# A change to a kernel

A Trainium2 kernel in raw Bass. Each change is traced through the code before it is run; then its result is given, and at the end why.

## The inputs

From the reference program:

~~~python
kernel_name = 'mk_seq_postln_d1_jaxref_r4_0fdc2e'
_drawn_inputs = setup_inputs
def setup_inputs(seed: int=0):
    np.random.seed(seed)
    _w = jnp.asarray
    def _L0_attn_setup():
        import jax, jax.numpy as jnp
        import numpy as np
        LN_EPS = 1e-05
        def _phi(x):
            return jax.nn.elu(x) + 1.0
        key = jax.random.key(seed)
        ks = jax.random.split(key, 5)
        B, N, D = (4, 2048, 256)
        s = 1.0 / np.sqrt(D)
        return {'H': jax.random.normal(ks[0], (B, N, D), dtype=jnp.float32), 'W_qkv': jax.random.normal(ks[1], (3 * D, D), dtype=jnp.float32) * s, 'b_qkv': jax.random.normal(ks[2], (3 * D,), dtype=jnp.float32) * 0.01, 'W_proj': jax.random.normal(ks[3], (D, D), dtype=jnp.float32) * s, 'b_proj': jax.random.normal(ks[4], (D,), dtype=jnp.float32) * 0.01, 'gamma': jnp.ones((D,), dtype=jnp.float32), 'beta': jnp.zeros((D,), dtype=jnp.float32)}
    _L0_attn_in = _L0_attn_setup()
    def _L0_ffn_setup():
        import jax, jax.numpy as jnp
        import numpy as np
        B, S, H = (4, 512, 256)
        E = 8
        GS = 2
        NG = E // GS
        F = int(H * 4 * (2.0 / 3.0))
        key = jax.random.key(seed)
        ks = jax.random.split(key, 7)
        sc_h = 1.0 / np.sqrt(H)
        sc_f = 1.0 / np.sqrt(F)
        return {'x': jax.random.normal(ks[0], (B, S, H), dtype=jnp.float32), 'Wr': jax.random.normal(ks[1], (H, E), dtype=jnp.float32) * sc_h, 'br': jnp.zeros((E,), dtype=jnp.float32), 'W_up': jax.random.normal(ks[2], (NG, H, F), dtype=jnp.float32) * sc_h, 'b_up': jax.random.normal(ks[3], (NG, F), dtype=jnp.float32) * 0.01, 'W_down': jax.random.normal(ks[4], (E, F, H), dtype=jnp.float32) * sc_f, 'b_down': jax.random.normal(ks[5], (E, H), dtype=jnp.float32) * 0.01}
    _L0_ffn_in = _L0_ffn_setup()
    _d = {'L0_attn_H': _L0_attn_in['H'], 'L0_attn_W_qkv': _L0_attn_in['W_qkv'], 'L0_attn_b_qkv': _L0_attn_in['b_qkv'], 'L0_attn_W_proj': _L0_attn_in['W_proj'], 'L0_attn_b_proj': _L0_attn_in['b_proj'], 'L0_attn_gamma': _L0_attn_in['gamma'], 'L0_attn_beta': _L0_attn_in['beta'], 'L0_ffn_Wr': _L0_ffn_in['Wr'], 'L0_ffn_br': _L0_ffn_in['br'], 'L0_ffn_W_up': _L0_ffn_in['W_up'], 'L0_ffn_b_up': _L0_ffn_in['b_up'], 'L0_ffn_W_down': _L0_ffn_in['W_down'], 'L0_ffn_b_down': _L0_ffn_in['b_down']}
    _x0 = _d['L0_attn_H']
    _d['L0_attn_H'] = jax.random.normal(jax.random.fold_in(jax.random.key(seed), 1), (1, 4096, 256), dtype=_x0.dtype)
    del _x0
    return _d
def setup_inputs(seed=0):
    import zlib
    import numpy as np
    out = dict(_drawn_inputs(seed))
    spreads = {'L0_attn_gamma': (1.0, 0.2), 'L0_attn_beta': (0.0, 0.1), 'L0_ffn_br': (0.0, 0.1)}
    factors = {'L0_ffn_b_up': 25.214, 'L0_ffn_b_down': 8.0}
    for name, (base, spread) in spreads.items():
        noise = np.random.default_rng([zlib.crc32(name.encode()), seed]).standard_normal(out[name].shape)
        drawn = base * np.exp(spread * noise) if base else spread * noise
        out[name] = jnp.asarray(drawn.astype(out[name].dtype))
    for name, factor in factors.items():
        out[name] = (out[name] * factor).astype(out[name].dtype)
    return out
~~~

## The kernel

This version passes the check below. Parts that the changes do not touch are left out, as marked.

~~~python
from contextlib import ExitStack
import numpy as np
import concourse.bass as bass
from concourse import mybir
P = 128
ALU = mybir.AluOpType
ACT = mybir.ActivationFunctionType
AX = mybir.AxisListType
F32 = mybir.dt.float32
BF16 = mybir.dt.bfloat16
I32 = mybir.dt.int32
N = 4096
D = 256
C = D // P
HEADS = 16
HD = D // HEADS
HH = HEADS // C
TB = 4
BLK = TB * P
NT = N // P
NB = NT // TB
E = 8
GS = 2
G = E // GS
F = int(D * 4 * (2.0 / 3.0))
FT = -(-F // P)
FR = F - (FT - 1) * P
KSEL = N // E
KT = KSEL // P
EPS = 1e-5
ROW = D + E
HC = D + 2
CH = 2 * P
NCH = N // CH
BITS = 30
RB = 2
ROUNDS = BITS // RB
CAND = (1 << RB) - 1
C_ID, C_HEAD, C_SAME, C_BEFORE, C_IOTA = (P * i for i in range(5))
C_HEAD8 = 5 * P
C_FOUR = C_HEAD8 + HH
C_TILE = C_FOUR + KT
C_PART = C_TILE + NT
C_HALF = C_PART + 1
C_EPS = C_HALF + TB
C_NEG = C_EPS + TB
C_ALL = C_NEG + TB
R_BK, R_BP, R_GAMMA, R_BETA = (D * i for i in range(4))
R_BR = 4 * D
R_ALL = R_BR + E
PER = N // 2 // P
HALF = PER // TB
def constants():
    p = np.arange(P)
    c = np.zeros((P, C_ALL), np.float32)
    c[:, C_ID:C_ID + P] = np.eye(P)
    c[:, C_HEAD:C_HEAD + P] = p[:, None] // HD == p // HD
    c[:, C_SAME:C_SAME + P] = p[:, None] % E == p % E
    c[:, C_BEFORE:C_BEFORE + P] = (p[:, None] % E == p % E) & (p[:, None] < p)
    c[:, C_IOTA:C_IOTA + P] = p
    c[:, C_HEAD8:C_HEAD8 + HH] = p[:, None] // HD == np.arange(HH)
    c[:, C_FOUR:C_FOUR + KT] = np.arange(KT)
    c[:, C_TILE:C_TILE + NT] = np.arange(NT)
    c[:, C_PART] = p
    c[:, C_HALF:C_HALF + TB] = -0.5
    c[:, C_EPS:C_EPS + TB] = EPS
    c[:, C_NEG:C_NEG + TB] = -1.0
    steps = [j << (BITS - RB * (r + 1)) for r in range(ROUNDS) for j in range(1, CAND + 1)]
    return c, np.tile(np.array(steps, np.int32), (P, 1))
def build(nc, x, xt, xtq, wqkv, bq, bv, wp, rows, wr, wup, bup, wdn, cst, steps, out):
    with ExitStack() as ctx:
        def sb(name, shape, dt=F32):
            return ctx.enter_context(nc.sbuf_tensor(name, shape, dt))
        def sem(name):
            return ctx.enter_context(nc.semaphore(name))
        table = nc.dram_tensor("table", [N, ROW], F32, kind="Internal").ap()
        ysum = nc.dram_tensor("ysum", [N, D], F32, kind="Internal").ap()
        ps = ctx.enter_context(nc.psum_tensor("ps", [P, 8, 512], F32))
        cs = sb("cs", [P, C_ALL])
        stp = sb("stp", [P, ROUNDS * CAND], I32)
        rw = sb("rw", [P, R_ALL])
        wqkv_s = sb("wqkv_s", [P, C, 3 * D])
        wp_s = sb("wp_s", [P, C, D])
        wr_s = sb("wr_s", [P, C, E])
# ... lines 85 to 87 left out
        h_all = sb("h_all", [P, NT, HC])
        ht_all = sb("ht_all", [P, C, N])
# ... lines 90 to 101 left out
        den = sb("den", [P, TB, HEADS])
        rden = sb("rden", [P, TB, HEADS])
        att = sb("att", [P, TB, D])
        att_t = sb("att_t", [P, TB, C, P])
        zb = sb("zb", [P, TB, D])
        zn = sb("zn", [P, 2, D])
        st = sb("st", [P, 2, 6])
        mv = sb("mv", [P, TB, 2])
        mv2 = sb("mv2", [P, TB, 2])
        ve = sb("ve", [P, TB])
        ve2 = sb("ve2", [P, TB])
        rstd = sb("rstd", [P, TB])
        rstd2 = sb("rstd2", [P, TB])
        xx = sb("xx", [P, 2, D])
        xb = sb("xb", [P, TB, D])
        us = sb("us", [P, TB, D])
        x1 = sb("x1", [P, TB, D])
        x1t = sb("x1t", [P, TB, C, P])
        lg = sb("lg", [P, NT, E])
        mx = sb("mx", [P, NT])
        sm = sb("sm", [P, NT])
# ... lines 123 to 160 left out
        s_keyw = sem("s_keyw")
        s_wts = sem("s_wts")
        s_ring = [sem(f"s_ring{i}") for i in range(2)]
        s_h = [sem(f"s_h{i}") for i in range(2)]
        s_ht = [sem(f"s_ht{i}") for i in range(2)]
        s_ones = sem("s_ones")
        s_kmm = sem("s_kmm")
        s_kx = sem("s_kx")
# ... lines 169 to 171 left out
        s_khmm = sem("s_khmm")
# ... lines 173 to 177 left out
        s_qmm = sem("s_qmm")
        s_qact = sem("s_qact")
        s_qread = sem("s_qread")
        s_q = sem("s_q")
        s_amm = sem("s_amm")
        s_den = sem("s_den")
        s_att = sem("s_att")
        s_attin = [sem(f"s_attin{i}") for i in range(2)]
        s_attmm = sem("s_attmm")
        s_attt = sem("s_attt")
        s_zmm = sem("s_zmm")
        s_zb = sem("s_zb")
        s_st = sem("s_st")
        s_st2 = sem("s_st2")
        s_mv = sem("s_mv")
        s_ve = sem("s_ve")
        s_rs = sem("s_rs")
        s_xx = sem("s_xx")
        s_xb = sem("s_xb")
        s_zn = sem("s_zn")
        s_us = sem("s_us")
        s_mv2 = sem("s_mv2")
        s_ve2 = sem("s_ve2")
        s_rs2 = sem("s_rs2")
        s_x1 = sem("s_x1")
        s_x1out = sem("s_x1out")
        s_x1free = sem("s_x1free")
        s_x1mm = sem("s_x1mm")
        s_x1t = sem("s_x1t")
        s_lmm = sem("s_lmm")
        s_lg = sem("s_lg")
        s_soft = sem("s_soft")
# ... lines 210 to 249 left out
        ident = cs[:, C_ID:C_ID + P]
# ... lines 251 to 255 left out
        xtq_t = xtq.rearrange("(c p) n -> p c n", p=P)
        block = ctx.enter_context(nc.Block())
        def pair_steps(eng, step):
            for j in range(4):
                step(0, j, "first")
            with eng.Fori(1, NB // 2 - 1) as i:
                for j in range(4):
                    step(i, j, "loop")
            for j in range(4):
                step(NB // 2 - 1, j, "last")
            for j in range(2):
                step(NB // 2, j, "drain")
        def tile_steps(eng, step):
            for kind, begin, end in (("attend", 0, HALF), ("begin", HALF, HALF + 1), ("both", HALF + 1, NB - 1),
                                     ("attended", NB - 1, NB), ("rows", NB, NB + HALF - 1),
                                     ("last", NB + HALF - 1, NB + HALF), ("drain", NB + HALF, NB + HALF + 1)):
                if end - begin == 1:
                    for t in range(TB):
                        step(begin, t, kind)
                else:
                    with eng.Fori(begin, end) as n:
                        for t in range(TB):
                            step(n, t, kind)
        def attends(kind):
            return kind in ("attend", "begin", "both", "attended")
        def prefetches(kind):
            return kind in ("attend", "begin", "both")
        def has_row(kind, t, lag):
            return {"attend": False, "begin": t >= lag, "drain": t < lag}.get(kind, True)
        def stand(eng, semaphore, value):
            eng.wait_ge(semaphore, value)
            eng.sem_inc(s_stood, 1)
        def has(kind, t, lag):
            return {"first": t >= lag, "drain": t < lag}.get(kind, True)
        @block.sync
        def _(sp):
            sp.dma_start(wqkv_s[:, :, D:2 * D], wqkv.rearrange("(c p) e -> p c e", p=P)[:, :, D:2 * D]).then_inc(s_keyw, 16)
            sp.dma_start(rw[:], rows).then_inc(s_keyw, 16)
            def load_block(i, half):
                b = 2 * i + half
                cols = bass.ds(b * BLK, BLK)
                sp.dma_start(ht_ring[:, half], xt_t[:, :, cols]).then_inc(s_ring[half], 16)
                sp.dma_start(h_all[:, bass.ds(b * TB, TB), 0:D], x_t[:, bass.ds(b * TB, TB), :]).then_inc(s_h[half], 16)
            load_block(0, 0)
            load_block(0, 1)
            sp.dma_start(cs[:], cst).then_inc(s_wts, 16)
            sp.dma_start(stp[:], steps).then_inc(s_wts, 16)
            for half in (0, 1):
                sp.dma_start(wqkv_s[:, :, 2 * D * half:2 * D * half + D],
                             wqkv.rearrange("(c p) e -> p c e", p=P)[:, :, 2 * D * half:2 * D * half + D]).then_inc(s_wts, 16)
            sp.dma_start(wp_s[:], wp.rearrange("(c p) e -> p c e", p=P)).then_inc(s_wts, 16)
            sp.dma_start(wr_s[:], wr.rearrange("(c p) e -> p c e", p=P)).then_inc(s_wts, 16)
            sp.dma_start(bq_s[:], bq).then_inc(s_wts, 16)
            sp.dma_start(bv_s[:], bv).then_inc(s_wts, 16)
            sp.dma_start(bup_s[:], bup).then_inc(s_wts, 16)
            with sp.Fori(1, NB // 2) as i:
                for half in range(2):
                    stand(sp, s_kmm, 4 * i + (2 * half - 2))
                    stand(sp, s_h[half], 16 * i)
                    load_block(i, half)
            with sp.Fori(0, NB // 2) as i:
                for half in range(2):
                    cols = bass.ds((2 * i + half) * BLK, BLK)
                    sp.dma_start(ht_all[:, :, cols], xtq_t[:, :, cols]).then_inc(s_ht[half], 16)
                    stand(sp, s_ht[half], 16 * i + 16)
            def load_up(g):
                sp.dma_start(wup_s[:], wup[bass.ds(g, 1)].rearrange("g (c p) f -> p (g c) f", p=P)).then_inc(s_wup, 16)
            def load_down(e):
                full = (FT - 1) * P
                sp.dma_start(wdn_s[:, 0:FT - 1, :],
                             wdn[bass.ds(e, 1), 0:full, :].rearrange("g (f p) d -> p (g f) d", p=P)).then_inc(s_wdn, 16)
                sp.dma_start(wdn_s[0:FR + 1, FT - 1:FT, :],
                             wdn[bass.ds(e, 1), full:F + 1, :].rearrange("g p d -> p g d")).then_inc(s_wdn, 16)
            load_up(0)
            load_down(0)
            def store_tile(n, t):
                stand(sp, s_x1, TB * n + (t + 1))
                tile = TB * n + t
                sp.dma_start(table_t[:, bass.ds(tile, 1), 0:D], x1[:, t:t + 1, :]).then_inc(s_x1out, 16)
                sp.dma_start(ysum_t[:, bass.ds(tile, 1), :], x1[:, t:t + 1, :]).then_inc(s_x1out, 16)
                stand(sp, s_x1out, 32 * TB * n + 32 * (t + 1))
                sp.sem_inc(s_x1free, 1)
# ... lines 338 to 367 left out
        def _(pe):
            def keys(i, j, kind):
# ... lines 370 to 380 left out
                if has(kind, j, 2):
                    back = j - 2
                    pe.wait_ge(s_key, 4 * i + (back + 1))
                    if j % 2 == 0:
                        if j == 0:
                            pe.wait_ge(s_h[1], 16 * i)
                        else:
                            pe.wait_ge(s_h[0], 16 * i + 16)
                    for u in range(2):
                        for c in range(C):
                            begins = kind == "first" and back == 0 and u == 0
                            ends_ = kind == "drain" and j == 1 and u == 1
                            mm = pe.matmul(ps[:, 2 + c, 0:HC], key[:, back % 4, u, c * P:(c + 1) * P],
                                           h_all[:, bass.ds(i * 8 + (2 * back + u), 1), :].rearrange("p a h -> p (a h)"),
                                           start=begins, stop=ends_, skip_group_check=True)
                    mm.then_inc(s_khmm, 1)
            pe.wait_ge(s_keyw, 32)
            pe.wait_ge(s_ones, 1)
            pair_steps(pe, keys)
            pe.wait_ge(s_wts, 16 * 9)
            pe.wait_ge(s_kh, 2)
            for c in range(C):
                for h in range(C):
                    pe.transpose(ps[:, 4, h * D + c * P:h * D + (c + 1) * P], kh[:, c, h * P:(h + 1) * P], ident)
# ... lines 405 to 412 left out
                              start=(h == 0), stop=False)
                mm = pe.matmul(ps[:, 6, half], k1row[:, half], bv_s[:, half], start=False, stop=True)
            mm.then_inc(s_kvmm, 1)
            pe.wait_ge(s_ht[0], 16 * (NB // 2))
            pe.wait_ge(s_ht[1], 16 * (NB // 2))
            def queries(n, m):
                for c in range(C):
                    mm = pe.matmul(ps[:, m, :], wqkv_s[:, c, m * P:(m + 1) * P], ht_all[:, c, bass.ds(n * BLK, BLK)],
                                   start=(c == 0), stop=(c == C - 1))
                mm.then_inc(s_qmm, 1)
            def tokens(n, t, kind):
                row = TB * (n - HALF) + t
                if attends(kind):
                    if t == 0:
                        pe.wait_ge(s_q, C * n + C)
                    pe.wait_ge(s_att, TB * n + (t + 1))
                    for c in range(C):
                        mm = pe.matmul(ps[:, 2 + t % 2, c * (P + HH):(c + 1) * (P + HH)], qt[:, c, t * P:(t + 1) * P],
                                       kvk[:, c, :], start=True, stop=True)
                    mm.then_inc(s_amm, 1)
                if has_row(kind, t, 1):
                    pe.wait_ge(s_attt, row)
                    pe.wait_ge(s_zb, row)
                    for c in range(C):
                        mm = pe.matmul(ps[:, 5 + (t - 1) % 2, 0:D], att_t[:, (t - 1) % TB, c, :], wp_s[:, c, :],
                                       start=(c == 0), stop=(c == C - 1))
                    mm.then_inc(s_zmm, 1)
                if has_row(kind, t, 4):
                    pe.wait_ge(s_x1t, row - 3)
                    for c in range(C):
                        mm = pe.matmul(ps[:, 7, D:D + E], x1t[:, t, c, :], wr_s[:, c, :], start=(c == 0), stop=(c == C - 1))
                    mm.then_inc(s_lmm, 1)
                if prefetches(kind) and t < C:
                    pe.wait_ge(s_qread, C * n + (t + 1))
                    queries(n + 1, t)
                if has_row(kind, t, 0):
                    pe.wait_ge(s_attin[t % 2], 32 * (n - HALF) + 16 * (t // 2 + 1))
                    for c in range(C):
                        mm = pe.transpose(ps[:, 4, c * P:(c + 1) * P], att[:, t, c * P:(c + 1) * P], ident)
                    mm.then_inc(s_attmm, 1)
                if has_row(kind, t, 3):
                    pe.wait_ge(s_x1, row - 2)
                    if has_row(kind, t, 4):
                        pe.wait_ge(s_lg, row - 3)
                    for c in range(C):
                        mm = pe.transpose(ps[:, 7, c * P:(c + 1) * P], x1[:, (t - 3) % TB, c * P:(c + 1) * P], ident)
                    mm.then_inc(s_x1mm, 1)
            for m in range(C):
                queries(0, m)
            pe.wait_ge(s_kv, 1)
            tile_steps(pe, tokens)
            pe.wait_ge(s_prob, 1)
            for h in range(2):
                mm = pe.transpose(ps[:, 0, h * P:(h + 1) * P], prob[:, h * NCH:(h + 1) * NCH, :].rearrange("p i e -> p (i e)"), ident)
            mm.then_inc(s_svmm, 1)
            with pe.Fori(0, ROUNDS) as r:
                pe.wait_ge(s_cnt, r + 1)
                pe.matmul(ps[:, 1, 0:CAND], cs[:, C_SAME:C_SAME + P], cnt[:], start=True, stop=True).then_inc(s_tot, 1)
            pe.wait_ge(s_sel, 1)
            pe.matmul(ps[:, 1, 0:1], cs[:, C_SAME:C_SAME + P], ends[:, 0:1], start=True, stop=True)
            pe.matmul(ps[:, 1, 1:2], cs[:, C_BEFORE:C_BEFORE + P], scan[:, CH - 1:CH], start=True, stop=True).then_inc(s_tot, 1)
            pe.wait_ge(s_sel, 2)
            pe.matmul(ps[:, 1, 0:1], cs[:, C_BEFORE:C_BEFORE + P], place[:, CH - 1:CH], start=True, stop=True).then_inc(s_tot, 1)
# ... lines 476 to 479 left out
            def lists(e):
                pe.wait_ge(s_hot, e + 1)
                for s in range(NT):
                    mm = pe.matmul(ps[:, 6, 0:2 * KT], hot[:, s, :], pay[:, s].rearrange("p w k -> p (w k)"),
                                   start=(s == 0), stop=(s == NT - 1))
                mm.then_inc(s_idmm, 1)
            def turn(e):
                pe.wait_ge(s_gat, 16 * KT * e + 16 * KT)
                for c in range(C):
                    for k in range(KT):
                        mm = pe.transpose(ps[:, 2 + c, k * P:(k + 1) * P], xg[:, k, c * P:(c + 1) * P], ident)
                mm.then_inc(s_xtmm, 1)
# ... lines 492 to 526 left out
        def _(dve):
            dve.memset(h_all[:, :, D:HC], 1.0).then_inc(s_ones, 1)
            dve.sem_inc(s_kx, 2)
            def keys(i, j, kind):
                if has(kind, j, 0):
# ... lines 532 to 534 left out
                    dve.tensor_tensor(kx[:, j % 2, :].rearrange("p (u d) -> p u d", u=2),
                                      ps[:, j % 2, :].rearrange("p (u d) -> p u d", u=2),
                                      rw[:, R_BK:R_BK + D].unsqueeze(1).to_broadcast([P, 2, D]), ALU.add).then_inc(s_kx, 1)
                if has(kind, j, 1):
                    dve.wait_ge(s_kexp, 4 * i + j)
                    b = (j - 1) % 2
                    dve.scalar_tensor_tensor(out=key[:, (j - 1) % 4].rearrange("p u d -> p (u d)"), in0=kx[:, b, :], scalar=0.0,
                                             in1=kexp[:, b, :], op0=ALU.max, op1=ALU.add).then_inc(s_key, 1)
            dve.wait_ge(s_keyw, 32)
            pair_steps(dve, keys)
            dve.wait_ge(s_khmm, NT // 2)
            for c in range(C):
                dve.tensor_copy(kh[:, c, :], ps[:, 2 + c, 0:HC]).then_inc(s_kh, 1)
# ... lines 548 to 554 left out
            dve.wait_ge(s_kvmm, 1)
            dve.tensor_tensor(kvk[:, :, 0:P], ps[:, 6, 0:D].rearrange("p (c v) -> p c v", c=C),
                              cs[:, C_HEAD:C_HEAD + P].unsqueeze(1).to_broadcast([P, C, P]), ALU.mult).then_inc(s_kv, 1)
            def make_q(n):
                for m in range(C):
                    dve.wait_ge(s_qread, C * n + (m + 1))
                    dve.scalar_tensor_tensor(out=qt[:, m, :], in0=qexp[:, m, :], scalar=1.0, in1=qrel[:, m, :],
                                             op0=ALU.min, op1=ALU.add).then_inc(s_q, 1)
            def tokens(n, t, kind):
                tile = TB * (n - HALF) + t
                if has_row(kind, t, 2):
                    u = (t - 2) % TB
                    dve.wait_ge(s_rs, tile - 1)
                    dve.tensor_scalar(zn[:, 0, :], zb[:, u, :], mv[:, u, 0:1], rstd[:, u:u + 1],
                                      ALU.subtract, ALU.mult).then_inc(s_zn, 1)
                    dve.wait_ge(s_zn, 2 * tile - 3)
                    dve.tensor_tensor(zn[:, 1, :], zn[:, 0, :], rw[:, R_GAMMA:R_GAMMA + D], ALU.mult).then_inc(s_zn, 1)
                    dve.wait_ge(s_zn, 2 * tile - 2)
                    dve.wait_ge(s_xb, tile - 1)
                    dve.tensor_tensor(us[:, u, :], zn[:, 1, :], xb[:, u, :], ALU.add).then_inc(s_us, 1)
                    dve.wait_ge(s_us, tile - 1)
                    dve.bn_stats(st[:, 1, :], us[:, u, :]).then_inc(s_st2, 1)
                if attends(kind):
                    dve.wait_ge(s_amm, TB * n + (t + 1))
                    bank = ps[:, 2 + t % 2, 0:C * (P + HH)].rearrange("p (c w) -> p c w", c=C)
                    dve.tensor_scalar(den[:, t].rearrange("p (c h) -> p c h", c=C), bank[:, :, P:P + HH], 1e-6, None,
                                      ALU.max).then_inc(s_den, 1)
                    dve.wait_ge(s_den, 2 * TB * n + (2 * t + 1))
                    dve.reciprocal(rden[:, t, :], den[:, t, :]).then_inc(s_den, 1)
                if has_row(kind, t, 2):
                    stand(dve, s_st2, tile - 1)
                    dve.bn_aggr(mv2[:, (t - 2) % TB, :], st[:, 1, :]).then_inc(s_mv2, 1)
                if attends(kind):
                    w = 0 if kind == "attend" else 1
                    j = bass.ds(TB * (n - HALF * w) + t, 1)
                    dve.wait_ge(s_den, 2 * TB * n + (2 * t + 2))
                    dve.tensor_tensor(heads[:, PER * w:PER * (w + 1), :].rearrange("p (c h) (j d) -> p c h j d", c=C, j=PER)[:, :, :, j, :].rearrange("p c h j d -> p c h (j d)"),
                                      bank[:, :, 0:P].rearrange("p c (h d) -> p c h d", h=HH),
                                      rden[:, t, :].rearrange("p (c h) -> p c h", c=C).unsqueeze(3).to_broadcast([P, C, HH, HD]),
                                      ALU.mult).then_inc(s_att, 1)
                if prefetches(kind) and t == TB - 1:
                    make_q(n + 1)
                if has_row(kind, t, 3):
                    u = (t - 3) % TB
                    dve.wait_ge(s_rs2, tile - 2)
                    dve.wait_ge(s_x1free, tile - 2)
                    dve.tensor_scalar(x1[:, u, :], us[:, u, :], mv2[:, u, 0:1], rstd2[:, u:u + 1],
                                      ALU.subtract, ALU.mult).then_inc(s_x1, 1)
                if has_row(kind, t, 4):
                    dve.wait_ge(s_lmm, tile - 3)
                    dve.tensor_tensor(lg[:, bass.ds(tile - 4, 1), :].rearrange("p a e -> p (a e)"), ps[:, 7, D:D + E],
                                      rw[:, R_BR:R_BR + E], ALU.add).then_inc(s_lg, 1)
                if has_row(kind, t, 1):
                    u = (t - 1) % TB
                    dve.wait_ge(s_zmm, tile)
                    dve.tensor_tensor(zb[:, u, :], ps[:, 5 + u % 2, 0:D], rw[:, R_BP:R_BP + D], ALU.add).then_inc(s_zb, 1)
                    dve.wait_ge(s_zb, tile + 2)
                    dve.bn_stats(st[:, 0, :], zb[:, u, :]).then_inc(s_st, 1)
                    stand(dve, s_st, tile)
                    dve.bn_aggr(mv[:, u, :], st[:, 0, :]).then_inc(s_mv, 1)
            dve.sem_inc(s_att, 2)
            dve.sem_inc(s_zb, 2)
            make_q(0)
            tile_steps(dve, tokens)
            wide = [P, NT, E]
            dve.wait_ge(s_lg, NT)
            dve.tensor_reduce(mx[:], lg[:], AX.X, ALU.max).then_inc(s_soft, 1)
            dve.wait_ge(s_soft, 1)
            dve.tensor_tensor(prob[:], lg[:], mx[:].unsqueeze(2).to_broadcast(wide), ALU.subtract).then_inc(s_soft, 1)
            dve.wait_ge(s_exp, 1)
            dve.tensor_reduce(sm[:], lg[:], AX.X, ALU.add).then_inc(s_soft, 1)
            dve.wait_ge(s_soft, 3)
            dve.reciprocal(mx[:], sm[:]).then_inc(s_soft, 1)
            dve.wait_ge(s_soft, 4)
            dve.tensor_tensor(prob[:], lg[:], mx[:].unsqueeze(2).to_broadcast(wide), ALU.mult).then_inc(s_prob, 1)
            dve.memset(thr[:], 0.0).then_inc(s_thr, 1)
            dve.memset(mid[0:64, FT - 1, :], 1.0).then_inc(s_midone, 1)
# ... lines 632 to 689 left out
            def numbers(e, k):
                dve.wait_ge(s_idmm, e + 1)
                dve.tensor_copy(idp[:], ps[:, 6, 0:2 * KT]).then_inc(s_idp, 1)
                dve.wait_ge(s_idp, e + 1)
                dve.scalar_tensor_tensor(out=idx[:, k, :], in0=idp[:, 0:KT], scalar=float(P), in1=idp[:, KT:2 * KT],
                                         op0=ALU.mult, op1=ALU.add).then_inc(s_idx, 1)
            def gates(e, k):
                dve.wait_ge(s_gat, 16 * KT * e + 16 * KT)
                dve.tensor_copy(gate[:, k, :].unsqueeze(2), xg[:, :, bass.ds(D + e, 1)]).then_inc(s_gate, 1)
# ... lines 699 to 720 left out
            def last_norm(i, half):
                b = 2 * i + half
                dve.wait_ge(s_yin[half], 16 * i + 16)
                dve.wait_ge(s_fnm, 2 * b + 2)
                for t in range(TB):
                    dve.bn_stats(fst[:, t % 2, :], h_all[:, bass.ds(b * TB + t, 1), 0:D].rearrange("p a d -> p (a d)")).then_inc(s_fst, 1)
                    stand(dve, s_fst, TB * b + (t + 1))
                    dve.bn_aggr(fmv[:, half, t, :], fst[:, t % 2, :]).then_inc(s_fmv, 1)
# ... lines 729 to 732 left out
        def _(act):
            def keys(i, j, kind):
# ... lines 735 to 740 left out
                act.wait_ge(s_kneg, 4 * i + (j + 1))
                act.activation(kexp[:, j % 2, :], kneg[:, j % 2, :], ACT.Exp, scale=-1.0).then_inc(s_kexp, 1)
            pair_steps(act, keys)
            def queries(n, m):
                act.wait_ge(s_qmm, C * n + (m + 1))
                act.activation(qrel[:, m, :], ps[:, m, :], ACT.Relu, bias=bq_s[:, m:m + 1])
                act.activation(qexp[:, m, :], ps[:, m, :], ACT.Exp, bias=bq_s[:, m:m + 1]).then_inc(s_qread, 1)
            def regroup(row, t):
                act.dma_start(att[:, t % TB:t % TB + 1, :], heads[:, bass.ds(row, 1), :]).then_inc(s_attin[t % 2], 16)
            def tokens(n, t, kind):
                tile = TB * (n - HALF) + t
                if prefetches(kind) and t < C:
                    act.wait_ge(s_q, C * n + (t + 1))
                    queries(n + 1, t)
                if kind == "begin" and t == 0:
                    act.wait_ge(s_att, PER + 2)
                    for row in range(2):
                        regroup(row, row)
                if has_row(kind, t, 0):
                    act.wait_ge(s_attmm, tile + 1)
                    act.copy(att_t[:, t].rearrange("p c k -> p (c k)"), ps[:, 4, 0:D]).then_inc(s_attt, 1)
                if has_row(kind, t, 3):
                    act.wait_ge(s_x1mm, tile - 2)
                    act.copy(x1t[:, (t - 3) % TB].rearrange("p c k -> p (c k)"), ps[:, 7, 0:D]).then_inc(s_x1t, 1)
                if has_row(kind, t, 0) and not (kind == "last" and t >= TB - 2):
                    if kind == "attended" and t == TB - 2:
                        act.wait_ge(s_att, NT + 2)
                    regroup(tile + 2, t + 2)
            act.wait_ge(s_wts, 16 * 9)
            for m in range(C):
                queries(0, m)
            tile_steps(act, tokens)
            act.wait_ge(s_soft, 2)
            act.activation(lg[:], prob[:], ACT.Exp).then_inc(s_exp, 1)
            def turn(e):
                act.wait_ge(s_xtmm, e + 1)
                for c in range(C):
                    act.copy(xgt[:, c, :], ps[:, 2 + c, :]).then_inc(s_xt, 1)
            def expert(g, k, last):
                e = GS * g + k
                for f in range(FT):
# ... lines 782 to 794 left out
            def last_norm(i, half):
                b = 2 * i + half
                stand(act, s_fnm, 2 * b + 6)
                for t in range(TB):
                    row = h_all[:, bass.ds(b * TB + t, 1), 0:D].rearrange("p a d -> p (a d)")
                    act.activation(row, row, ACT.Identity, bias=fnm[:, half, t:t + 1], scale=frs[:, half, t:t + 1]).then_inc(s_fin, 1)
# ... lines 801 to 805 left out
        def _(pool):
            def tokens(n, t, kind):
                tile = TB * (n - HALF) + t
                if has_row(kind, t, 2):
                    u = (t - 2) % TB
                    pool.wait_ge(s_mv2, tile - 1)
                    pool.tensor_tensor(ve2[:, u:u + 1], mv2[:, u, 1:2], cs[:, C_EPS:C_EPS + 1], ALU.add).then_inc(s_ve2, 1)
                    pool.wait_ge(s_ve2, tile - 1)
                    pool.tensor_tensor(rstd2[:, u:u + 1], ve2[:, u:u + 1], cs[:, C_HALF:C_HALF + 1], ALU.pow).then_inc(s_rs2, 1)
                if has_row(kind, t, 1):
                    u = (t - 1) % TB
                    row = h_all[:, bass.ds(tile - 1, 1), 0:D].rearrange("p a d -> p (a d)")
                    pool.tensor_tensor(xx[:, u % 2, :], row, row, ALU.add).then_inc(s_xx, 1)
                    pool.wait_ge(s_xx, tile)
                    pool.tensor_tensor(xb[:, u, :], xx[:, u % 2, :], rw[:, R_BETA:R_BETA + D], ALU.add).then_inc(s_xb, 1)
                    pool.wait_ge(s_mv, tile)
                    pool.tensor_tensor(ve[:, u:u + 1], mv[:, u, 1:2], cs[:, C_EPS:C_EPS + 1], ALU.add).then_inc(s_ve, 1)
                    pool.wait_ge(s_ve, tile)
                    pool.tensor_tensor(rstd[:, u:u + 1], ve[:, u:u + 1], cs[:, C_HALF:C_HALF + 1], ALU.pow).then_inc(s_rs, 1)
            pool.wait_ge(s_keyw, 32)
            pool.wait_ge(s_wts, 16 * 9)
            for half in range(2):
                pool.wait_ge(s_h[half], 16 * (NB // 2))
            tile_steps(pool, tokens)
            pool.wait_ge(s_x1out, 32 * NT)
            pool.wait_ge(s_probout, 16)
            def gather(e, k, slot_used):
                if slot_used:
                    pool.wait_ge(s_xtmm, e)
                    pool.wait_ge(s_gate, e)
                stand(pool, s_idx, e + 1)
                for j in range(KT):
                    pool.indirect_dma_start(out=xg[:, j, :], out_offset=None, in_=table[:, :],
                                            in_offset=bass.IndirectOffsetOnAxis(ap=idx[:, k, j:j + 1], axis=0)).then_inc(s_gat, 16)
# ... lines 840 to 871 left out
def kernel(L0_attn_H, L0_attn_W_qkv, L0_attn_b_qkv, L0_attn_W_proj, L0_attn_b_proj, L0_attn_gamma, L0_attn_beta,
# ... lines 873 to 901 left out
    for name, a in ins.items():
        a = np.ascontiguousarray(a)
        arrays[name] = a
        args.append(nc.dram_tensor(name, a.shape, mybir.dt.from_np(a.dtype), kind="ExternalInput").ap())
    args.append(nc.dram_tensor("out", (N, D), F32, kind="ExternalOutput").ap())
# ... lines 907 to 910 left out
~~~

## The check

Each version is built for the chip and then run in the instruction-level simulator with its race detector on. The run must end, and the outputs must be finite and agree with the reference within bounds. A version can fail by a data race, a semaphore race, a deadlock, NaN or inf, wrong values, a read of memory that it has not written, or a refusal by the build. The simulator fills memory that was never written with NaN and refuses most reads of bytes that still belong to an earlier tile.

## Change 1, to the kernel above

~~~diff
--- before.py
+++ after.py
@@ -44,11 +44,13 @@
 C_HALF = C_PART + 1
 C_EPS = C_HALF + TB
 C_NEG = C_EPS + TB
-C_ALL = C_NEG + TB
+C_PICK = C_NEG + TB
+C_ALL = C_PICK + P
 R_BK, R_BP, R_GAMMA, R_BETA = (D * i for i in range(4))
 R_BR = 4 * D
 R_ALL = R_BR + E
 PER = N // 2 // P
+PARTS = 3
 HALF = PER // TB
 def constants():
     p = np.arange(P)
@@ -65,6 +67,7 @@
     c[:, C_HALF:C_HALF + TB] = -0.5
     c[:, C_EPS:C_EPS + TB] = EPS
     c[:, C_NEG:C_NEG + TB] = -1.0
+    c[:, C_PICK:C_PICK + P] = ((p % 32 == 0) & (p // 32 < PARTS))[:, None]
     steps = [j << (BITS - RB * (r + 1)) for r in range(ROUNDS) for j in range(1, CAND + 1)]
     return c, np.tile(np.array(steps, np.int32), (P, 1))
 def build(nc, x, xt, xtq, wqkv, bq, bv, wp, rows, wr, wup, bup, wdn, cst, steps, out):
@@ -102,21 +105,22 @@
         den = sb("den", [P, TB, HEADS])
         rden = sb("rden", [P, TB, HEADS])
         att = sb("att", [P, TB, D])
-        att_t = sb("att_t", [P, TB, C, P])
-        zb = sb("zb", [P, TB, D])
-        zn = sb("zn", [P, 2, D])
+        turned = sb("turned", [P, TB, 2 * C, P])
+        zg = sb("zg", [P, TB, D])
         st = sb("st", [P, 2, 6])
         mv = sb("mv", [P, TB, 2])
         mv2 = sb("mv2", [P, TB, 2])
         ve = sb("ve", [P, TB])
         ve2 = sb("ve2", [P, TB])
+        nm = sb("nm", [P, TB])
         rstd = sb("rstd", [P, TB])
         rstd2 = sb("rstd2", [P, TB])
-        xx = sb("xx", [P, 2, D])
-        xb = sb("xb", [P, TB, D])
+        shift2 = sb("shift2", [P, TB])
         us = sb("us", [P, TB, D])
         x1 = sb("x1", [P, TB, D])
-        x1t = sb("x1t", [P, TB, C, P])
+        bp_left = sb("bp_left", [P, D])
+        bp_parts = sb("bp_parts", [PARTS * 32, D], BF16)
+        pick_parts = sb("pick_parts", [PARTS * 32, P], BF16)
         lg = sb("lg", [P, NT, E])
         mx = sb("mx", [P, NT])
         sm = sb("sm", [P, NT])
@@ -162,7 +166,8 @@
         s_wts = sem("s_wts")
         s_ring = [sem(f"s_ring{i}") for i in range(2)]
         s_h = [sem(f"s_h{i}") for i in range(2)]
-        s_ht = [sem(f"s_ht{i}") for i in range(2)]
+        s_ht = sem("s_ht")
+        s_x2b = sem("s_x2b")
         s_ones = sem("s_ones")
         s_kmm = sem("s_kmm")
         s_kx = sem("s_kx")
@@ -183,27 +188,25 @@
         s_den = sem("s_den")
         s_att = sem("s_att")
         s_attin = [sem(f"s_attin{i}") for i in range(2)]
-        s_attmm = sem("s_attmm")
-        s_attt = sem("s_attt")
+        s_parts = sem("s_parts")
+        s_turnmm = sem("s_turnmm")
+        s_turned = sem("s_turned")
         s_zmm = sem("s_zmm")
-        s_zb = sem("s_zb")
         s_st = sem("s_st")
         s_st2 = sem("s_st2")
         s_mv = sem("s_mv")
+        s_zg = sem("s_zg")
         s_ve = sem("s_ve")
         s_rs = sem("s_rs")
-        s_xx = sem("s_xx")
-        s_xb = sem("s_xb")
-        s_zn = sem("s_zn")
         s_us = sem("s_us")
         s_mv2 = sem("s_mv2")
         s_ve2 = sem("s_ve2")
+        s_nm = sem("s_nm")
         s_rs2 = sem("s_rs2")
+        s_shift2 = sem("s_shift2")
         s_x1 = sem("s_x1")
         s_x1out = sem("s_x1out")
         s_x1free = sem("s_x1free")
-        s_x1mm = sem("s_x1mm")
-        s_x1t = sem("s_x1t")
         s_lmm = sem("s_lmm")
         s_lg = sem("s_lg")
         s_soft = sem("s_soft")
@@ -308,16 +311,18 @@
             sp.dma_start(bq_s[:], bq).then_inc(s_wts, 16)
             sp.dma_start(bv_s[:], bv).then_inc(s_wts, 16)
             sp.dma_start(bup_s[:], bup).then_inc(s_wts, 16)
+            def load_queries(b):
+                cols = bass.ds(b * BLK, BLK)
+                sp.dma_start(ht_all[:, :, cols], xtq_t[:, :, cols]).then_inc(s_ht, 16)
             with sp.Fori(1, NB // 2) as i:
                 for half in range(2):
                     stand(sp, s_kmm, 4 * i + (2 * half - 2))
                     stand(sp, s_h[half], 16 * i)
                     load_block(i, half)
-            with sp.Fori(0, NB // 2) as i:
-                for half in range(2):
-                    cols = bass.ds((2 * i + half) * BLK, BLK)
-                    sp.dma_start(ht_all[:, :, cols], xtq_t[:, :, cols]).then_inc(s_ht[half], 16)
-                    stand(sp, s_ht[half], 16 * i + 16)
+            load_queries(0)
+            with sp.Fori(1, NB) as b:
+                stand(sp, s_ht, 16 * b)
+                load_queries(b)
             def load_up(g):
                 sp.dma_start(wup_s[:], wup[bass.ds(g, 1)].rearrange("g (c p) f -> p (g c) f", p=P)).then_inc(s_wup, 16)
             def load_down(e):
@@ -329,7 +334,7 @@
             load_up(0)
             load_down(0)
             def store_tile(n, t):
-                stand(sp, s_x1, TB * n + (t + 1))
+                stand(sp, s_x1, TB * n + (t + 1 + TB))
                 tile = TB * n + t
                 sp.dma_start(table_t[:, bass.ds(tile, 1), 0:D], x1[:, t:t + 1, :]).then_inc(s_x1out, 16)
                 sp.dma_start(ysum_t[:, bass.ds(tile, 1), :], x1[:, t:t + 1, :]).then_inc(s_x1out, 16)
@@ -394,10 +399,19 @@
                                            h_all[:, bass.ds(i * 8 + (2 * back + u), 1), :].rearrange("p a h -> p (a h)"),
                                            start=begins, stop=ends_, skip_group_check=True)
                     mm.then_inc(s_khmm, 1)
+            def queries(n, m):
+                for c in range(C):
+                    mm = pe.matmul(ps[:, m, :], wqkv_s[:, c, m * P:(m + 1) * P], ht_all[:, c, bass.ds(n * BLK, BLK)],
+                                   start=(c == 0), stop=(c == C - 1))
+                mm.then_inc(s_qmm, 1)
             pe.wait_ge(s_keyw, 32)
             pe.wait_ge(s_ones, 1)
             pair_steps(pe, keys)
             pe.wait_ge(s_wts, 16 * 9)
+            pe.wait_ge(s_kx, NT // 2 + 2)
+            pe.wait_ge(s_ht, 16)
+            for m in range(C):
+                queries(0, m)
             pe.wait_ge(s_kh, 2)
             for c in range(C):
                 for h in range(C):
@@ -413,15 +427,31 @@
                               start=(h == 0), stop=False)
                 mm = pe.matmul(ps[:, 6, half], k1row[:, half], bv_s[:, half], start=False, stop=True)
             mm.then_inc(s_kvmm, 1)
-            pe.wait_ge(s_ht[0], 16 * (NB // 2))
-            pe.wait_ge(s_ht[1], 16 * (NB // 2))
-            def queries(n, m):
-                for c in range(C):
-                    mm = pe.matmul(ps[:, m, :], wqkv_s[:, c, m * P:(m + 1) * P], ht_all[:, c, bass.ds(n * BLK, BLK)],
-                                   start=(c == 0), stop=(c == C - 1))
-                mm.then_inc(s_qmm, 1)
             def tokens(n, t, kind):
                 row = TB * (n - HALF) + t
+                if has_row(kind, t, 1):
+                    pe.wait_ge(s_turned, row + 1)
+                    pe.wait_ge(s_zg, row)
+                    bank = ps[:, 5 + (t - 1) % 2, 0:D]
+                    pe.matmul(bank, pick_parts[:], bp_parts[:], start=True, stop=False)
+                    for c in range(C):
+                        mm = pe.matmul(bank, turned[:, (t - 1) % TB, c, :], wp_s[:, c, :], start=False, stop=(c == C - 1))
+                    mm.then_inc(s_zmm, 1)
+                turns = 0
+                if has_row(kind, t, 0) or has_row(kind, t, 3):
+                    pe.wait_ge(s_turned, row + 1)
+                if has_row(kind, t, 0):
+                    pe.wait_ge(s_attin[t % 2], 32 * (n - HALF) + 16 * (t // 2 + 1))
+                    for c in range(C):
+                        mm = pe.transpose(ps[:, 4, c * P:(c + 1) * P], att[:, t, c * P:(c + 1) * P], ident)
+                    turns = 1
+                if has_row(kind, t, 3):
+                    pe.wait_ge(s_x1, row - 2 + TB)
+                    for c in range(C):
+                        mm = pe.transpose(ps[:, 4, D + c * P:D + (c + 1) * P], x1[:, (t - 3) % TB, c * P:(c + 1) * P], ident)
+                    turns = 1
+                if turns:
+                    mm.then_inc(s_turnmm, 1)
                 if attends(kind):
                     if t == 0:
                         pe.wait_ge(s_q, C * n + C)
@@ -430,36 +460,19 @@
                         mm = pe.matmul(ps[:, 2 + t % 2, c * (P + HH):(c + 1) * (P + HH)], qt[:, c, t * P:(t + 1) * P],
                                        kvk[:, c, :], start=True, stop=True)
                     mm.then_inc(s_amm, 1)
-                if has_row(kind, t, 1):
-                    pe.wait_ge(s_attt, row)
-                    pe.wait_ge(s_zb, row)
-                    for c in range(C):
-                        mm = pe.matmul(ps[:, 5 + (t - 1) % 2, 0:D], att_t[:, (t - 1) % TB, c, :], wp_s[:, c, :],
-                                       start=(c == 0), stop=(c == C - 1))
-                    mm.then_inc(s_zmm, 1)
-                if has_row(kind, t, 4):
-                    pe.wait_ge(s_x1t, row - 3)
-                    for c in range(C):
-                        mm = pe.matmul(ps[:, 7, D:D + E], x1t[:, t, c, :], wr_s[:, c, :], start=(c == 0), stop=(c == C - 1))
-                    mm.then_inc(s_lmm, 1)
                 if prefetches(kind) and t < C:
                     pe.wait_ge(s_qread, C * n + (t + 1))
+                    if t == 0:
+                        pe.wait_ge(s_ht, 16 * n + 32)
                     queries(n + 1, t)
-                if has_row(kind, t, 0):
-                    pe.wait_ge(s_attin[t % 2], 32 * (n - HALF) + 16 * (t // 2 + 1))
+                if has_row(kind, t, 3):
+                    pe.wait_ge(s_turned, row + 2)
                     for c in range(C):
-                        mm = pe.transpose(ps[:, 4, c * P:(c + 1) * P], att[:, t, c * P:(c + 1) * P], ident)
-                    mm.then_inc(s_attmm, 1)
-                if has_row(kind, t, 3):
-                    pe.wait_ge(s_x1, row - 2)
-                    if has_row(kind, t, 4):
-                        pe.wait_ge(s_lg, row - 3)
-                    for c in range(C):
-                        mm = pe.transpose(ps[:, 7, c * P:(c + 1) * P], x1[:, (t - 3) % TB, c * P:(c + 1) * P], ident)
-                    mm.then_inc(s_x1mm, 1)
-            for m in range(C):
-                queries(0, m)
+                        mm = pe.matmul(ps[:, 7, bass.ds((row - 3) * E, E)], turned[:, t, C + c, :], wr_s[:, c, :],
+                                       start=(c == 0), stop=(c == C - 1))
+                    mm.then_inc(s_lmm, 1)
             pe.wait_ge(s_kv, 1)
+            pe.wait_ge(s_parts, 8)
             tile_steps(pe, tokens)
             pe.wait_ge(s_prob, 1)
             for h in range(2):
@@ -540,6 +553,14 @@
                     b = (j - 1) % 2
                     dve.scalar_tensor_tensor(out=key[:, (j - 1) % 4].rearrange("p u d -> p (u d)"), in0=kx[:, b, :], scalar=0.0,
                                              in1=kexp[:, b, :], op0=ALU.max, op1=ALU.add).then_inc(s_key, 1)
+                if kind in ("loop", "last"):
+                    double(4 * i + (j - 4))
+            def double(pair):
+                dve.wait_ge(s_khmm, pair + 1)
+                tiles = h_all[:, bass.ds(2 * pair, 2), 0:D]
+                dve.scalar_tensor_tensor(out=tiles, in0=tiles, scalar=2.0,
+                                         in1=rw[:, R_BETA:R_BETA + D].unsqueeze(1).to_broadcast([P, 2, D]),
+                                         op0=ALU.mult, op1=ALU.add).then_inc(s_x2b, 1)
             dve.wait_ge(s_keyw, 32)
             pair_steps(dve, keys)
             dve.wait_ge(s_khmm, NT // 2)
@@ -555,6 +576,21 @@
             dve.wait_ge(s_kvmm, 1)
             dve.tensor_tensor(kvk[:, :, 0:P], ps[:, 6, 0:D].rearrange("p (c v) -> p c v", c=C),
                               cs[:, C_HEAD:C_HEAD + P].unsqueeze(1).to_broadcast([P, C, P]), ALU.mult).then_inc(s_kv, 1)
+            for pair in range(NT // 2 - 4, NT // 2):
+                double(pair)
+            dve.tensor_copy(pick_parts[:], cs[0:PARTS * 32, C_PICK:C_PICK + P]).then_inc(s_parts, 1)
+            dve.tensor_copy(bp_parts[:], rw[0:PARTS * 32, R_BP:R_BP + D]).then_inc(s_parts, 1)
+            done = 2
+            for part in range(1, PARTS):
+                at = slice(32 * part, 32 * part + 32)
+                src = rw[at, R_BP:R_BP + D]
+                for _ in range(part):
+                    dve.wait_ge(s_parts, done)
+                    dve.tensor_tensor(bp_left[at, :], src, bp_parts[at, :], ALU.subtract).then_inc(s_parts, 1)
+                    dve.wait_ge(s_parts, done + 1)
+                    dve.tensor_copy(bp_parts[at, :], bp_left[at, :]).then_inc(s_parts, 1)
+                    src = bp_left[at, :]
+                    done += 2
             def make_q(n):
                 for m in range(C):
                     dve.wait_ge(s_qread, C * n + (m + 1))
@@ -565,13 +601,10 @@
                 if has_row(kind, t, 2):
                     u = (t - 2) % TB
                     dve.wait_ge(s_rs, tile - 1)
-                    dve.tensor_scalar(zn[:, 0, :], zb[:, u, :], mv[:, u, 0:1], rstd[:, u:u + 1],
-                                      ALU.subtract, ALU.mult).then_inc(s_zn, 1)
-                    dve.wait_ge(s_zn, 2 * tile - 3)
-                    dve.tensor_tensor(zn[:, 1, :], zn[:, 0, :], rw[:, R_GAMMA:R_GAMMA + D], ALU.mult).then_inc(s_zn, 1)
-                    dve.wait_ge(s_zn, 2 * tile - 2)
-                    dve.wait_ge(s_xb, tile - 1)
-                    dve.tensor_tensor(us[:, u, :], zn[:, 1, :], xb[:, u, :], ALU.add).then_inc(s_us, 1)
+                    dve.wait_ge(s_x1, tile - 1)
+                    dve.scalar_tensor_tensor(out=us[:, u, :], in0=zg[:, u, :], scalar=rstd[:, u:u + 1],
+                                             in1=h_all[:, bass.ds(tile - 2, 1), 0:D].rearrange("p a d -> p (a d)"),
+                                             op0=ALU.mult, op1=ALU.add).then_inc(s_us, 1)
                     dve.wait_ge(s_us, tile - 1)
                     dve.bn_stats(st[:, 1, :], us[:, u, :]).then_inc(s_st2, 1)
                 if attends(kind):
@@ -594,30 +627,25 @@
                                       ALU.mult).then_inc(s_att, 1)
                 if prefetches(kind) and t == TB - 1:
                     make_q(n + 1)
-                if has_row(kind, t, 3):
-                    u = (t - 3) % TB
-                    dve.wait_ge(s_rs2, tile - 2)
-                    dve.wait_ge(s_x1free, tile - 2)
-                    dve.tensor_scalar(x1[:, u, :], us[:, u, :], mv2[:, u, 0:1], rstd2[:, u:u + 1],
-                                      ALU.subtract, ALU.mult).then_inc(s_x1, 1)
-                if has_row(kind, t, 4):
-                    dve.wait_ge(s_lmm, tile - 3)
-                    dve.tensor_tensor(lg[:, bass.ds(tile - 4, 1), :].rearrange("p a e -> p (a e)"), ps[:, 7, D:D + E],
-                                      rw[:, R_BR:R_BR + E], ALU.add).then_inc(s_lg, 1)
                 if has_row(kind, t, 1):
                     u = (t - 1) % TB
+                    bank = ps[:, 5 + u % 2, 0:D]
                     dve.wait_ge(s_zmm, tile)
-                    dve.tensor_tensor(zb[:, u, :], ps[:, 5 + u % 2, 0:D], rw[:, R_BP:R_BP + D], ALU.add).then_inc(s_zb, 1)
-                    dve.wait_ge(s_zb, tile + 2)
-                    dve.bn_stats(st[:, 0, :], zb[:, u, :]).then_inc(s_st, 1)
+                    dve.bn_stats(st[:, 0, :], bank).then_inc(s_st, 1)
                     stand(dve, s_st, tile)
                     dve.bn_aggr(mv[:, u, :], st[:, 0, :]).then_inc(s_mv, 1)
+                    dve.wait_ge(s_mv, tile)
+                    dve.scalar_tensor_tensor(out=zg[:, u, :], in0=bank, scalar=mv[:, u, 0:1], in1=rw[:, R_GAMMA:R_GAMMA + D],
+                                             op0=ALU.subtract, op1=ALU.mult).then_inc(s_zg, 1)
             dve.sem_inc(s_att, 2)
-            dve.sem_inc(s_zb, 2)
+            dve.sem_inc(s_zg, 2)
             make_q(0)
             tile_steps(dve, tokens)
             wide = [P, NT, E]
-            dve.wait_ge(s_lg, NT)
+            dve.wait_ge(s_lmm, NT)
+            dve.tensor_tensor(lg[:], ps[:, 7, 0:NT * E].rearrange("p (s e) -> p s e", e=E),
+                              rw[:, R_BR:R_BR + E].unsqueeze(1).to_broadcast([P, NT, E]), ALU.add).then_inc(s_lg, 1)
+            dve.wait_ge(s_lg, 1)
             dve.tensor_reduce(mx[:], lg[:], AX.X, ALU.max).then_inc(s_soft, 1)
             dve.wait_ge(s_soft, 1)
             dve.tensor_tensor(prob[:], lg[:], mx[:].unsqueeze(2).to_broadcast(wide), ALU.subtract).then_inc(s_soft, 1)
@@ -756,16 +784,23 @@
                     act.wait_ge(s_att, PER + 2)
                     for row in range(2):
                         regroup(row, row)
-                if has_row(kind, t, 0):
-                    act.wait_ge(s_attmm, tile + 1)
-                    act.copy(att_t[:, t].rearrange("p c k -> p (c k)"), ps[:, 4, 0:D]).then_inc(s_attt, 1)
-                if has_row(kind, t, 3):
-                    act.wait_ge(s_x1mm, tile - 2)
-                    act.copy(x1t[:, (t - 3) % TB].rearrange("p c k -> p (c k)"), ps[:, 7, 0:D]).then_inc(s_x1t, 1)
+                first = 0 if has_row(kind, t, 0) else C
+                last = 2 * C if has_row(kind, t, 3) else C
+                if first < last:
+                    act.wait_ge(s_turnmm, tile + 1)
+                    act.copy(turned[:, t, first:last, :].rearrange("p c k -> p (c k)"), ps[:, 4, first * P:last * P]).then_inc(s_turned, 1)
+                if has_row(kind, t, 2):
+                    u = (t - 2) % TB
+                    act.wait_ge(s_shift2, tile - 1)
+                    act.wait_ge(s_x1free, tile - 1)
+                    act.activation(x1[:, u, :], us[:, u, :], ACT.Identity, bias=shift2[:, u:u + 1],
+                                   scale=rstd2[:, u:u + 1]).then_inc(s_x1, 1)
                 if has_row(kind, t, 0) and not (kind == "last" and t >= TB - 2):
                     if kind == "attended" and t == TB - 2:
                         act.wait_ge(s_att, NT + 2)
                     regroup(tile + 2, t + 2)
+            act.sem_inc(s_turned, 1)
+            act.sem_inc(s_x1, TB)
             act.wait_ge(s_wts, 16 * 9)
             for m in range(C):
                 queries(0, m)
@@ -810,22 +845,19 @@
                     u = (t - 2) % TB
                     pool.wait_ge(s_mv2, tile - 1)
                     pool.tensor_tensor(ve2[:, u:u + 1], mv2[:, u, 1:2], cs[:, C_EPS:C_EPS + 1], ALU.add).then_inc(s_ve2, 1)
+                    pool.tensor_tensor(nm[:, u:u + 1], mv2[:, u, 0:1], cs[:, C_NEG:C_NEG + 1], ALU.mult).then_inc(s_nm, 1)
                     pool.wait_ge(s_ve2, tile - 1)
                     pool.tensor_tensor(rstd2[:, u:u + 1], ve2[:, u:u + 1], cs[:, C_HALF:C_HALF + 1], ALU.pow).then_inc(s_rs2, 1)
+                    pool.wait_ge(s_nm, tile - 1)
+                    pool.wait_ge(s_rs2, tile - 1)
+                    pool.tensor_tensor(shift2[:, u:u + 1], nm[:, u:u + 1], rstd2[:, u:u + 1], ALU.mult).then_inc(s_shift2, 1)
                 if has_row(kind, t, 1):
                     u = (t - 1) % TB
-                    row = h_all[:, bass.ds(tile - 1, 1), 0:D].rearrange("p a d -> p (a d)")
-                    pool.tensor_tensor(xx[:, u % 2, :], row, row, ALU.add).then_inc(s_xx, 1)
-                    pool.wait_ge(s_xx, tile)
-                    pool.tensor_tensor(xb[:, u, :], xx[:, u % 2, :], rw[:, R_BETA:R_BETA + D], ALU.add).then_inc(s_xb, 1)
                     pool.wait_ge(s_mv, tile)
                     pool.tensor_tensor(ve[:, u:u + 1], mv[:, u, 1:2], cs[:, C_EPS:C_EPS + 1], ALU.add).then_inc(s_ve, 1)
                     pool.wait_ge(s_ve, tile)
                     pool.tensor_tensor(rstd[:, u:u + 1], ve[:, u:u + 1], cs[:, C_HALF:C_HALF + 1], ALU.pow).then_inc(s_rs, 1)
-            pool.wait_ge(s_keyw, 32)
             pool.wait_ge(s_wts, 16 * 9)
-            for half in range(2):
-                pool.wait_ge(s_h[half], 16 * (NB // 2))
             tile_steps(pool, tokens)
             pool.wait_ge(s_x1out, 32 * NT)
             pool.wait_ge(s_probout, 16)
~~~

### Trace

1. Hunks in order.
- Constants: `C_PICK` (128 columns of `cs`) and `PARTS = 3`.
- Buffers: `turned`, `zg`, `nm`, `shift2`, `bp_left`, and bf16 `bp_parts` and `pick_parts` arrive; `att_t`, `zb`, `zn`, `xx`, `xb`, `x1t` go.
- Semaphores: one `s_ht` for two; new `s_x2b`, `s_parts`, `s_turnmm`, `s_turned`, `s_zg`, `s_nm`, `s_shift2`.
- sync: query blocks load one by one; `store_tile` waits on `s_x1` with `+ TB`.
- PE: `queries(0, m)` moves ahead of the kh transposes; `tokens` is reordered to projection, turns in bank 4, attention in banks 2/3, query prefetch in banks 0/1, logits in bank 7.
- DVE: `double` rewrites `h_all` in place; the bias is split into bf16 parts; `us` and `zg` are fused; one final `lg`.
- ACT: one `turned` copy; `x1` moves here; initial increments of `s_turned` and `s_x1`.
- Pool: adds `nm` and `shift2`; drops `xx`, `xb` and the waits on `s_keyw` and `s_h`.

2. Does the single `s_ht` mix two loads in flight? `load_queries(0)` gives 16. Each later block b follows `stand(sp, s_ht, 16 * b)`, so one load is in flight at a time. PE needs block n+1 and waits `16 * n + 32`: 32 at n=0, which is two loads, and 128 for block 7. The counts agree.

3. May the early `queries(0, m)` overwrite banks 0 and 1 before the keys are read out? PE waits `s_kx >= NT // 2 + 2 = 18`. DVE adds 2 at the start and one per pair, and 16 pairs make 18, so DVE's last read is finished. Part of ACT's `keys` is left out; its printed part reads `kneg` in SBUF.

4. Does `double` change tiles that PE still needs? The loop kinds cover i=1..3, hence pairs 0 to 11; pairs 12 to 15 follow later. Each waits `s_khmm >= pair + 1`, issued by the matmul that read the tiles. The write covers columns 0:D only, so the ones columns survive. At step (1,0) pair 0 was multiplied at PE's step (0,2), so no cycle forms. DVE's later reads of `h_all` come after its waits on `s_parts`, increments of later DVE instructions on a strict FIFO engine.

5. Are the bias parts right? `bp_parts` starts as bf16(b) on 96 partitions. Partitions 32–63 get one residual and 64–95 get two. `s_parts` runs 2, then 4, then 8, and PE waits for 8. `pick_parts` has ones in rows 0, 32 and 64 only, so the product adds the three parts. Both SBUF inputs of each subtraction start in the same quadrant, as the Trainium skill on VectorE asks. `cs` is loaded by then, because `s_kvmm` follows PE's wait `s_wts >= 144`.

6. Bank 5/6 reuse and `us` reuse. PE for tile row-1 waits `s_zg >= row`; with the initial 2 this means tile row-3 has left the bank. DVE writes `us` for tile-2 after `s_x1 >= tile - 1`; with the initial TB=4 this means x1 of tile-6 is done. Each equals the distance to the buffer's previous user.

7. Turn counts. ACT starts `s_turned` at 1, and the copy for row r makes it r+2. PE at row waits `row + 1` before rewriting bank 4, so the copy of row-1 is done; the logits wait `row + 2`, the copy of the same row. In the drain, t=0..2 keep one turn each. Bank 7's logits use `start` per 8 columns; the Trainium skill on PSUM says the flag clears bits, not data, and every earlier group there is complete.

8. Pool and `x1`. `shift2` waits on `s_nm` and `s_rs2` at tile-1. ACT's `x1` for tile-2 waits `s_shift2 >= tile - 1` and `s_x1free >= tile - 1`; the removed DVE line had tile-2 for tile-3, the same relation to the produced tile.

9. Does PE's new order agree with ACT's order at the first row? PER = 4096/2/128 = 16 and HALF = 16/4 = 4, so "begin" is n=4. At t=0, `has_row("begin", 0, 0)` is true and lags 1 and 3 are false. PE passes `s_turned >= 1` through ACT's initial increment, then meets `pe.wait_ge(s_attin[t % 2], 32 * (n - HALF) + 16 * (t // 2 + 1))`: `s_attin[0] >= 16`. Only afterwards come attention and `queries(n + 1, t)`.

10. Who raises `s_attin[0]`? Only `regroup`. During "attend", `has_row` is False at lag 0, so nothing was regrouped for n=0..3. The first calls are ACT's under `kind == "begin" and t == 0`. Just before them stand the unchanged lines `act.wait_ge(s_q, C * n + (t + 1))` and `queries(n + 1, t)`. That `queries(5, 0)` begins with `act.wait_ge(s_qmm, C * n + (m + 1))`, which is 2*5+1 = 11.

11. Can `s_qmm` be 11 already? PE's `queries(0, m)` gives 2. The prefetches at n=0..3 give two each, 8 more. The total is 10. The eleventh comes from PE's prefetch at n=4, t=0, which now lies behind the `s_attin[0]` wait on PE's own queue. In the old order the prefetch preceded that wait. The cycle is closed: PE waits for ACT's regroup, and ACT waits for PE's query matmul. Each queue stops at its wait, and DVE then stops at `s_amm`, whose next matmul is behind PE's wait too.

12. Might something fail earlier? The "attend" trips n=0..3 run only attention and prefetch, whose mutual order on PE is unchanged, and steps 2 to 5 found the start-up ordered. No printed line offers a second increment of `s_attin`; the left-out ACT lines lie in the keys and expert parts and after `last_norm`. The cycle depends on program order alone, so it is met on every schedule. The forecast is a hang at the first "begin" step, before any x1 row is produced.

Verdict before the run: it deadlocks (chance of passing: 3 in 100).

### Result

The version deadlocked.

~~~text
DeadlockException: Deadlock detected!
simulate(): machine quiescent with 23 timeline(s) still parked — deadlock:
  core 0 I-161: parked on SemWait { wait: SyncWait { sync_type: semaphore, id: 146, ant_name: Some("s_x1"), wait_mode: sem_ge_reg, wait_value: None, wait_reg: Some("SP_tmp_158") }, receive_overhead_ns: 0 }
  core 0 I-2003: parked on SemWait { wait: SyncWait { sync_type: semaphore, id: 125, ant_name: Some("s_amm"), wait_mode: sem_ge_imm, wait_value: Some(17), wait_reg: None }, receive_overhead_ns: 7 }
  core 0 I-3017: parked on SemWait { wait: SyncWait { sync_type: semaphore, id: 121, ant_name: Some("s_qmm"), wait_mode: sem_ge_imm, wait_value: Some(11), wait_reg: None }, receive_overhead_ns: 8 }
[cut]
~~~

## Trying a fix

Steps 9 to 11 found it: I-3017 is ACT's `s_qmm` 11, I-2003 is DVE's `s_amm` 17, and I-161 is sync's `s_x1`. The first regroups need only `s_att` 18, which n=3 supplies, so they move before the prefetch; PE keeps its new order.

~~~diff
--- before.py
+++ after.py
@@ -778,11 +778,11 @@
             def tokens(n, t, kind):
                 tile = TB * (n - HALF) + t
-                if prefetches(kind) and t < C:
-                    act.wait_ge(s_q, C * n + (t + 1))
-                    queries(n + 1, t)
                 if kind == "begin" and t == 0:
                     act.wait_ge(s_att, PER + 2)
                     for row in range(2):
                         regroup(row, row)
+                if prefetches(kind) and t < C:
+                    act.wait_ge(s_q, C * n + (t + 1))
+                    queries(n + 1, t)
                 first = 0 if has_row(kind, t, 0) else C
                 last = 2 * C if has_row(kind, t, 3) else C
~~~

Sixteen attend steps plus the initial 2 give `s_att` 18 without ACT's begin prefetch, so PE gets `s_attin[0]` and then raises `s_qmm` to 11. Later regroups stand two rows ahead. At n=7, t=2 the `s_att` 34 wait needs PE's turn of row 15, whose copy, regroup and x1 precede it. Counts balance in the drain. The risk is a fault in the row phase that never ran, or in left-out lines. Chance of passing: 87 in 100.

The patched version failed with a data race.

~~~text
RaceCondition: Single-core race (core 0)
READ(zg) without proper synchronization with prior op WRITE(zg) which is DVE instruction #131, but this READ is only synchronized with DVE instructions through #130.
Prior Instruction I-2020 : DVE TensorScalarPtr wait:S[s_mv]>=1 out=[dt.float32@zg_set:[[1024, 128], [1, 256]]] in=[dt.float32@ps_set+2560:[[4096, 128], [1, 256]], dt.float32@mv_set:[[8, 128], [1, 1]], dt.float32@rw_set+512:[[1032, 128], [1, 256]]] op0=AluOpType.subtract reverse0=False op1=AluOpType.mult reverse1=False apply_transpose=False is_tensor_scalar_addr=False is_scalar_tensor_tensor=True is_tensor_tensor_scan=False negate_second_output=False  update:S[s_zg]++1
[cut]
~~~

### A second try, on top of the first

The first fault is gone: the run is past the regroups and shows a race that the hang hid. I-2020, DVE #131, is the fused write of `zg`, behind `s_mv` 1 and raising `s_zg`. The unordered read is, by the code, change 1's fused `us`. Its waits on `s_rs` lead through Pool back to `s_mv`, raised by `bn_aggr`, which is #130, one instruction short; `s_x1` is older still. The old path had `zb` written before `bn_stats`, so the `s_mv` chain covered it. DVE has to wait for its own write. `s_zg` starts at 2 and tile-2 makes it tile+1, so the wait belongs before `us`. The other new DVE chains, over `us`, `mv`, `bp_left`, `bp_parts` and `lg`, have waits; `double`'s writes precede later `s_parts` and `s_mv` increments that are waited for.

~~~diff
--- before.py
+++ after.py
@@ -603,4 +603,5 @@
                     dve.wait_ge(s_rs, tile - 1)
                     dve.wait_ge(s_x1, tile - 1)
+                    dve.wait_ge(s_zg, tile + 1)
                     dve.scalar_tensor_tensor(out=us[:, u, :], in0=zg[:, u, :], scalar=rstd[:, u:u + 1],
                                              in1=h_all[:, bass.ds(tile - 2, 1), 0:D].rearrange("p a d -> p (a d)"),
~~~

At tile 2 the count is 2 plus two writes, 4, and the wait asks for 3+... exactly tile+1 = 3 at the step's read of tile 0, since only tile 0 is then written. In the drain, tile 33 asks for 34, the full total of 2+32. The increment always precedes the wait on DVE's own queue, so no cycle forms. What remains is a hidden fault in the later row steps or in left-out lines. Chance of passing: 84 in 100.

The patched version passed the check.

The pass confirms both patches together; nothing was run on a chip. They cure the two faults and give up no part of the change. The first cycle could also be broken on PE, with the prefetch before the `s_attin` wait. "2 plus two writes, 4" is false: tile 1 is written later in that step, so the count is 2+1 = 3. "whose copy" is false too: PE's turn of row 15 follows row 14's copy.

## Why change 1 failed

The first rule comes from the code: a semaphore cycle in the program order of two queues. In the passing kernel ACT also put its queries first, but PE issued `queries(n + 1, t)` before the `s_attin` wait. A chip would hang too, as the Trainium skill on hangs names unsatisfiable waits as a cause (not run).

The second rule is the race detector's: a read needs a wait that covers the write, on the same engine too, where an explicit drain between the two serves as well. The wait may count the write's own increment or one of a later compute instruction on the writer's in-order queue; here `s_mv` came from an earlier one.

The trace in hindsight. The forecast was right, by the true cause. Steps 9 to 11 decided it, and they hold.

Step 6 checked the bank and the `us` slot but not the read of `zg`: the trace named no second fault, and the first try's run showed one.

Steps 3 and 12 leaned in part on left-out ACT lines; the parked 11 supports step 12. The hang left the row steps unexercised. The patched version ran them and passed, which agrees with what steps 6 to 8 claim there, the `zg` read apart.

To carry over. When a change reorders one engine's steps inside a pipeline loop, walk the first trip of each phase against the other engine's unchanged order, and check whether a wait moved forward depends on something that engine does only after a result now issued later. When a change fuses steps, check also that each wait still covers the last write before the read.
